# A change to a kernel

A Trainium2 kernel in raw Bass. Each change is traced through the code before it is run; then its result is given, and at the end why.

## The inputs

The reference program's inputs, by name, type and shape:

~~~text
x: float32 [128, 32, 512]
cond_128: float32 [128, 128]
L0_cond_W0: float32 [128, 128]
L0_cond_b0: float32 [128]
L0_cond_W1: float32 [128, 128]
L0_cond_b1: float32 [128]
L0_cond_W2: float32 [128, 8]
L0_cond_b2: float32 [8]
L0_cond_weight: float32 [8, 32, 32, 1]
L0_cond_bias_k: float32 [8, 32]
L0_ffn_W_base: float32 [512, 512]
L0_ffn_b_base: float32 [512]
L0_ffn_A_w: float32 [16, 512]
L0_ffn_B_w: float32 [512, 16]
L0_ffn_router_w: float32 [8, 512]
L0_ffn_cores: float32 [8, 16, 16]
~~~

## The kernel

This version passes the check below. Parts that the changes do not touch are left out, as marked.

~~~python
from contextlib import ExitStack
import concourse.bass as bass
from concourse import mybir
F32 = mybir.dt.float32
F32R = mybir.dt.float32r
ALU = mybir.AluOpType
ACT = mybir.ActivationFunctionType
AX_X = mybir.AxisListType.X
P = 128
WARM = {"start": 8, "condT": 2, "h1": 3, "h2": 1}
def adaln_ffn(nc, x, cond, W0, b0, W1, b1, W2, b2, weight, bias_k, W_base, b_base, A_w, B_w,
              router_w, cores, out):
    BATCH, CH, D = x.shape
    KC = W2.shape[1]
    O = W_base.shape[0]
    E, R, _ = cores.shape
    SPT = P // CH
    TILES = BATCH * CH // P
    PAIRS = TILES // 2
    LAST = TILES - 1
    DC = D // P
    OH = O // 2
    OB = O // P
    SM = R + E
    COLS = (OH + SM, OH)
    SCALING = 2.0
    KO = KC * CH
    KCH = KO // P
    SK = SPT * KC
    assert E * R == P and O == DC * P and D % P == 0 and KO % P == 0 and TILES % 8 == 0 and BATCH == P
    assert DC == SPT and CH == 32
    HIGH, MIDDLE, LOW, BIAS = 0, 32, 64, 96
    NBIAS = 5
    XBUFS = 8
    OBUFS = 8
    RBUFS = 8
    TBUFS = 4
    UBUFS = 6
    ABUFS = 4
    EARLY = 2
    LOW_DVE = 3
    S0 = 4
    LATE = TILES - 2
# ... lines 44 to 46 left out
    with ExitStack() as ctx:
        def sb(name, shape, dt=F32):
            return ctx.enter_context(nc.sbuf_tensor(name, shape, dt))
        def ps(name, shape):
            return ctx.enter_context(nc.psum_tensor(name, shape, F32))
        def sem(name):
            return ctx.enter_context(nc.semaphore(name))
        ident = sb("ident", [P, P])
        one = sb("one", [P, 1])
        gelu_one = sb("gelu_one", [P, 1])
        exp_one = sb("exp_one", [P, 1])
        ones_row = sb("ones_row", [1, P])
        cond_sb = sb("cond_sb", [P, P])
        condT = sb("condT", [P, P])
        W0_sb = sb("W0_sb", [P, P])
        W1_sb = sb("W1_sb", [P, P])
        W2_sb = sb("W2_sb", [P, KC])
        b0_col = sb("b0_col", [P, 1])
        b1_col = sb("b1_col", [P, 1])
        b2_row = sb("b2_row", [1, KC])
        h1T = sb("h1T", [P, P])
        h2T = sb("h2T", [P, P])
        cnmax = sb("cnmax", [P, 1])
# ... lines 70 to 80 left out
        attm = sb("attm", [SK, TILES])
        kwn = sb("kwn", [P, KCH, CH])
        kw4 = sb("kw4", [P, KCH, SPT, CH])
        kwrep = sb("kwrep", [P, KC, CH])
        kbrep = sb("kbrep", [SK, CH])
        kbblk = sb("kbblk", [SK, SPT, CH])
# ... lines 87 to 91 left out
        aggb_col = sb("aggb_col", [P, TILES])
# ... lines 93 to 97 left out
        cores_sb = sb("cores_sb", [P, R])
        WT_h = sb("WT_h", [P, DC, 2, COLS[0]], F32R)
        WT_l = sb("WT_l", [P, DC, 2, COLS[0]], F32R)
        wsum_s = sb("wsum_s", [P, SM])
# ... lines 102 to 104 left out
        wsum_a = sb("wsum_a", [SM, 1])
# ... lines 106 to 124 left out
        zT_l = sb("zT_l", [P, 2 * P], F32R)
        tail_s = sb("tail_s", [P, 2, 2, P], F32R)
        out_sb = sb("out_sb", [P, OBUFS, O])
        banks = ps("banks", [P, 7, 512])
        pz = ps("pz", [P, 512])
        R1, U0 = 4, 5
        xT_bank = (U0 + 1, 1)
        def xT_ps_of(t):
            return banks[:, xT_bank[t]].rearrange("p (c n) -> p c n", c=DC)
        w_banks = [banks[:, c] for c in range(OB)]
        arT = banks[:, R1, 0:DC * SM]
        kwrep_ps = banks[:, R1, 0:KO]
        attcol_ps = banks[:, R1, 0:TILES * KC]
        bwT = banks[0:2 * R, 3]
        wsumT = banks[0:OB, 2, 0:P]
        attm_ps = pz[0:SK, 0:TILES]
        aggb_col_ps = pz[:, P:P + TILES]
        aggb_row_ps = pz[0:TILES, 2 * P:3 * P]
        wsum_bc = pz[:, 3 * P:3 * P + SM]
        zT_ps_t = pz[:, 0:2 * P]
        mT_ps_t = pz[0:BIAS, 2 * P:4 * P]
        def u_no(t, h):
            if t >= LATE:
                return 2 * LATE + 1 + (t - LATE) + 2 * h
            return 2 * t + h + 1
        def u_bank(t, h):
            if t == 1:
                return h
            if t >= LATE:
                return U0 + (t - LATE + h) % 2
            return U0 + h
        def r1_bank(t):
            return {27: U0, 29: U0 + 1, 31: U0}.get(t, R1)
        halves = ((26, 0), (27, 0), (26, 1), (27, 1), (28, 1), (28, 0), (29, 0), (29, 1), (30, 0), (31, 0))
        HALVED = halves[0][0]
        def half_no(t, h):
            return halves.index((t, h)) + 1
        def u_ps_of(t, h):
            return banks[:, u_bank(t, h), 0:COLS[h]]
        ld_cond, ld_w0, ld_w1, ld_w2 = sem("ld_cond"), sem("ld_w0"), sem("ld_w1"), sem("ld_w2")
        ld_b0, ld_b1, ld_b2, ld_kw, ld_kb = sem("ld_b0"), sem("ld_b1"), sem("ld_b2"), sem("ld_kw"), sem("ld_kb")
        ld_ar, ld_bw, ld_bb = sem("ld_ar"), sem("ld_bw"), sem("ld_bb")
        ld_wb = [sem(f"ld_wb{c}") for c in range(OB)]
        ld_cores = sem("ld_cores")
        ld_x = [sem(f"ld_x{j}") for j in range(XBUFS)]
        ld_r = [sem(f"ld_r{j}") for j in range(RBUFS // 2)]
        stored = [sem(f"stored{j}") for j in range(OBUFS)]
        rows_back, tail_rows = sem("rows_back"), sem("tail_rows")
        one_set, ones_set, zeros_set, w0_h_ok = sem("one_set"), sem("ones_set"), sem("zeros_set"), sem("w0_h_ok")
        masks_ok, sel4_ok, sel_ok, kw4_ok = sem("masks_ok"), sem("sel4_ok"), sem("sel_ok"), sem("kw4_ok")
        kwrep_ps_ok, kwrep_ok, kbblk_ok = sem("kwrep_ps_ok"), sem("kwrep_ok"), sem("kbblk_ok")
        ident_ok, tail_s_set = sem("ident_ok"), sem("tail_s_set")
        condT_ps, condT_ok = sem("condT_ps"), sem("condT_ok")
        h1_ps, h1_ok, h2_ps, h2_ok = sem("h1_ps"), sem("h1_ok"), sem("h2_ps"), sem("h2_ok")
        clog_ps, cnmax_ok, cexp_ok = sem("clog_ps"), sem("cnmax_ok"), sem("cexp_ok")
        crinv_ok, att_t_ok, att_s_ok = sem("crinv_ok"), sem("att_t_ok"), sem("att_s_ok")
        attcol_ps_ok, attcol_ok, attm_ps_ok, attm_ok = (
            sem("attcol_ps_ok"), sem("attcol_ok"), sem("attm_ps_ok"), sem("attm_ok"))
        term_ok, half_ok, quarter_ok, mixed_ok = sem("term_ok"), sem("half_ok"), sem("quarter_ok"), sem("mixed_ok")
        ablk_ok, ah_ok, al_ok = sem("ablk_ok"), sem("ah_ok"), sem("al_ok")
        aggb_ps, aggb_hl_ok, aggb_col_ok = sem("aggb_ps"), sem("aggb_hl_ok"), sem("aggb_col_ok")
        arT_ps, arT_h_ok, arT_l_ok = sem("arT_ps"), sem("arT_h_ok"), sem("arT_l_ok")
        wT_ps, wT_h_ok, wT_l_ok = sem("wT_ps"), sem("wT_h_ok"), sem("wT_l_ok")
        wsum_d_ok, wsum_act_ok, wsum_a_ok, wsum_bc_ps, wsum_ps = (
            sem("wsum_d_ok"), sem("wsum_act_ok"), sem("wsum_a_ok"), sem("wsum_bc_ps"), sem("wsum_ps"))
        wsum_h_ok, wsum_l_ok, wsum_s_ok, sbias_ok, sbias_p_ok = (
            sem("wsum_h_ok"), sem("wsum_l_ok"), sem("wsum_s_ok"), sem("sbias_ok"), sem("sbias_p_ok"))
        bb_h_ok, bb_l_ok = sem("bb_h_ok"), sem("bb_l_ok")
        bwT_ps, bwT_h_ok, bwT_l_ok = sem("bwT_ps"), sem("bwT_h_ok"), sem("bwT_l_ok")
        core_h_ok, core_l_ok = sem("core_h_ok"), sem("core_l_ok")
        xT_ps, xT_ok, xT_h_ok, xT_ld_ok, xT_lp_ok = (
            sem("xT_ps"), sem("xT_ok"), sem("xT_h_ok"), sem("xT_ld_ok"), sem("xT_lp_ok"))
# ... lines 197 to 204 left out
        def wait_past(eng, semaphore, n):
            if n > 0:
                eng.wait_ge(semaphore, n)
        def wait_low_x(eng, t):
            if t < LOW_DVE:
                eng.wait_ge(xT_ld_ok, t + 2)
            else:
                eng.wait_ge(xT_lp_ok, t - LOW_DVE + 1)
        @block.sync
        def _(sp):
            def load_wb(c):
                sp.dma_start(Wb_sb[:, c, :], W_base[c * P:(c + 1) * P, :]).then_inc(ld_wb[c], 16)
            def load_x(t):
                sp.dma_start(x_sb[:, t % XBUFS, :], x_t[t]).then_inc(ld_x[t % XBUFS], 16)
            def load_r(j):
                t, slot = 2 * j + EARLY, 2 * j % RBUFS * SPT
                wait_past(sp, xT_ok, 2 * j + 2 - RBUFS)
                for q in range(DC):
                    sp.dma_start(x_re[q * CH:(q + 1) * CH, slot:slot + 2 * SPT],
                                 x_q[q][:, t * SPT:(t + 2) * SPT]).then_inc(ld_r[j % (RBUFS // 2)], 16)
            sp.dma_start(cond_sb[:], cond).then_inc(ld_cond, 16)
            sp.dma_start(W0_sb[:], W0).then_inc(ld_w0, 16)
            sp.dma_start(W1_sb[:], W1).then_inc(ld_w1, 16)
            sp.dma_start(ar_sb[0:R, :], A_w).then_inc(ld_ar, 16)
            sp.dma_start(ar_sb[R:SM, :], router_w).then_inc(ld_ar, 16)
            load_wb(0)
            load_wb(1)
            load_x(0)
            load_wb(2)
            load_wb(3)
            load_x(1)
            for j in range(RBUFS // 2):
                load_r(j)
            sp.wait_ge(aggb_hl_ok, 2)
            for r, part in enumerate((0, 1, 0)):
                sp.dma_start(bias_rows[BIAS + r:BIAS + r + 1, :],
                             aggb_hl[:, part, :].bitcast(F32)).then_inc(rows_back, 16)
            sp.wait_ge(zeros_set, 1)
            sp.wait_ge(bb_l_ok, 1)
            sp.dma_start(tail_w[BIAS + 3:BIAS + NBIAS, :].bitcast(F32),
# ... lines 245 to 256 left out
            for t in range(TILES):
                if t < HALVED:
                    sp.wait_ge(final_ok, t + 1)
                elif t < LATE:
                    sp.wait_ge(final_half_ok, max(half_no(t, 0), half_no(t, 1)))
                else:
                    sp.wait_ge(final_half_ok, half_no(t, 0))
# ... lines 264 to 273 left out
            for j in range(OBUFS):
                sp.wait_ge(stored[j], 16 * (TILES // OBUFS + (1 if j == LAST % OBUFS else 0)))
        @block.gpsimd
        def _(pool):
            def low_x(t):
                pool.wait_ge(xT_h_ok, t + 1)
                pool.tensor_tensor(xT_l[:, t % TBUFS], xT[:, t % 2], xT_h[:, t % TBUFS].bitcast(F32),
                                   ALU.subtract).then_inc(xT_lp_ok, 1)
            def mixing_terms(p):
                flat = term[:].rearrange("p n k o -> p n (k o)")
# ... lines 284 to 296 left out
            def mixing_blocks(p):
                pool.wait_ge(mixed_ok, p + 1)
                wait_past(pool, al_ok, p)
                pool.tensor_tensor(ablk[:], term[:, :, 0:1, :].to_broadcast([P, 2, SPT, CH]),
                                   bmask[:].unsqueeze(1).unsqueeze(3).to_broadcast([P, 2, SPT, CH]),
                                   ALU.mult).then_inc(ablk_ok, 1)
            def mixing_matrices(p):
                mixing_terms(p)
                mixing_blocks(p)
            def low_matrices(p):
                pool.wait_ge(ah_ok, p + 1)
                pool.tensor_tensor(A_l[:, p % ABUFS].rearrange("p n t -> p (n t)"),
                                   ablk[:].rearrange("p n s o -> p (n s o)"),
                                   A_h[:, p % ABUFS].rearrange("p n t -> p (n t)").bitcast(F32),
                                   ALU.subtract).then_inc(al_ok, 1)
            def bias_rows_of(p):
                if p == 0:
                    pool.wait_ge(rows_back, 16 * 3)
                wait_past(pool, tail_ps, 2 * p - 2)
                pool.tensor_copy(tail_s[BIAS:BIAS + 3, p % 2].rearrange("p n t -> p (n t)"),
                                 bias_rows[BIAS:BIAS + 3, p * 2 * P:(p + 1) * 2 * P]).then_inc(brow_ok, 1)
            pool.memset(ident[:], 0.0).then_inc(ident_ok, 1)
            pool.wait_ge(ident_ok, 1)
            pool.affine_select(out=ident[:], in_=ident[:], compare_op=ALU.not_equal, fill=1.0, base=0,
                               pattern=[[-1, P]], channel_multiplier=1).then_inc(ident_ok, 1)
            pool.dma_start(kwn[:], weight.rearrange("(c k) o i one -> (k o) c (i one)", c=KCH)).then_inc(ld_kw, 16)
            pool.dma_start(kbrep[:], bias_k.unsqueeze(0).to_broadcast([SPT, KC, CH])).then_inc(ld_kb, 16)
            pool.dma_start(bb_row[:], b_base.unsqueeze(0)).then_inc(ld_bb, 16)
            pool.memset(core_h[:].bitcast(F32), 0.0)
            pool.memset(core_hl[:].bitcast(F32), 0.0)
            pool.memset(tail_w[:].bitcast(F32), 0.0).then_inc(zeros_set, 1)
            pool.wait_ge(zeros_set, 1)
            pool.memset(tail_s[BIAS:P].bitcast(F32), 1.0).then_inc(tail_s_set, 1)
            pool.wait_ge(tail_s_set, 1)
            pool.wait_ge(ld_kw, 16)
            pool.tensor_copy(kw4[:], kwn[:].unsqueeze(2).to_broadcast([P, KCH, SPT, CH])).then_inc(kw4_ok, 1)
            pool.wait_ge(kw4_ok, 1)
            pool.wait_ge(ld_kb, 16)
            pool.wait_ge(masks_ok, 3)
            pool.tensor_tensor(kbblk[:], kbrep[:].unsqueeze(1).to_broadcast([SK, SPT, CH]),
                               skmask[:].unsqueeze(2).to_broadcast([SK, SPT, CH]), ALU.mult).then_inc(kbblk_ok, 1)
            pool.wait_ge(kbblk_ok, 1)
            pool.wait_ge(ld_bb, 16)
            pool.tensor_copy(bb_hl[0:1, 0, :], bb_row[:]).then_inc(bb_h_ok, 1)
            pool.wait_ge(bb_h_ok, 1)
            pool.tensor_tensor(bb_hl[0:1, 1, :], bb_row[:], bb_hl[0:1, 0, :].bitcast(F32),
                               ALU.subtract).then_inc(bb_l_ok, 1)
            pool.wait_ge(bb_l_ok, 1)
            for n in range(2):
                pool.dma_start(Bw_sb[:, :, n, :], B_w.rearrange("(c p) r -> p c r", p=P)).then_inc(ld_bw, 16)
            pool.dma_start(cores_sb[:], cores.rearrange("e r q -> (e r) q")).then_inc(ld_cores, 16)
            pool.wait_ge(kwrep_ok, 1)
            pool.wait_ge(attcol_ok, 1)
            mixing_matrices(0)
            low_matrices(0)
            pool.wait_ge(al_ok, 1)
            mixing_terms(1)
            pool.wait_ge(mixed_ok, 2)
            low_x(3)
            pool.wait_ge(xT_lp_ok, 1)
            mixing_blocks(1)
            pool.wait_ge(ablk_ok, 2)
            low_x(4)
            pool.wait_ge(xT_lp_ok, 2)
            low_matrices(1)
            pool.wait_ge(al_ok, 2)
            low_x(5)
            pool.wait_ge(xT_lp_ok, 3)
            bias_rows_of(0)
            pool.wait_ge(brow_ok, 1)
            pool.wait_ge(wsum_s_ok, 1)
            pool.wait_ge(aggb_col_ok, 1)
            pool.tensor_tensor(sbias[:, S0:TILES], aggb_col[:, S0:TILES].unsqueeze(2).to_broadcast([P, TILES - S0, SM]),
                               wsum_s[:].unsqueeze(1).to_broadcast([P, TILES - S0, SM]), ALU.mult).then_inc(sbias_p_ok, 1)
            pool.wait_ge(sbias_p_ok, 1)
            for p in range(2, PAIRS):
                pool.wait_ge(brow_ok, p - 1)
                mixing_matrices(p)
                if p < PAIRS - 1:
                    pool.wait_ge(ablk_ok, p + 1)
                    low_x(2 * p + 2)
                    pool.wait_ge(xT_lp_ok, 2 * p)
                    low_matrices(p)
                    pool.wait_ge(al_ok, p + 1)
                    low_x(2 * p + 3)
                    pool.wait_ge(xT_lp_ok, 2 * p + 1)
                else:
                    low_matrices(p)
# ... lines 385 to 389 left out
        def _(pe):
            def product(t, h, c0=0, c1=DC):
                if c0 > 0:
                    pass
                elif t == 0:
                    pe.wait_ge(wT_l_ok, DC // 2 * (h + 1))
                    if h == 0:
                        pe.wait_ge(arT_l_ok, 1)
                elif t == 2:
                    pe.wait_ge(u_l_ok, u_no(0, h))
                elif t >= LATE:
                    if h == 0:
                        pe.wait_ge(u_l_ok, u_no(LATE - 1, t - LATE))
                    elif t == LATE:
                        pe.wait_ge(u_l_ok, u_no(LAST, 0))
                    else:
                        pe.wait_ge(final_half_ok, half_no(27, 1))
                elif t > 2:
                    pe.wait_ge(u_l_ok, u_no(t - 1, h))
                if c0 == 0 and h == 0 and t > 0:
                    wait_low_x(pe, t)
                for c in range(c0, c1):
                    if t == 0 and h == 0:
                        pe.wait_ge(xT_ld_ok, c // (DC // 2) + 1)
                    for n, (a, w) in enumerate(((xT_h, WT_h), (xT_h, WT_l), (xT_l, WT_h))):
                        last = pe.matmul(u_ps_of(t, h), a[:, t % TBUFS, c, :], w[:, c, h, 0:COLS[h]],
                                         start=(c == 0 and n == 0), stop=(c == DC - 1 and n == 2))
                if c1 == DC:
                    last.then_inc(u_ps, 1)
            def mix(t, h, bank):
                pe.wait_ge(u_l_ok, u_no(t, h))
                pe.wait_ge(al_ok, t // 2 + 1)
                a, n = t // 2 % ABUFS, t % 2
                for m, (left, right) in enumerate(((A_h, u_h), (A_h, u_l), (A_l, u_h))):
                    last = pe.matmul(banks[:, bank, 0:COLS[h]], left[:, a, n, :], right[:, t % UBUFS, h, 0:COLS[h]],
                                     start=(m == 0), stop=(m == 2))
                return last
            def mix_first(t):
                if t < 2:
                    pe.wait_ge(u_l_ok, u_no(1, t))
                elif t == 2:
                    pe.wait_ge(wsum_l_ok, 1)
                elif t == 3:
                    pe.wait_ge(bwT_l_ok, 1)
                if t >= LATE:
                    pe.wait_ge(final_half_ok, half_no(t - 4, 0))
                else:
                    wait_past(pe, final_ok, t - 3)
                mix(t, 0, t % 4).then_inc(mix_ps, 1)
# ... lines 439 to 454 left out
            def z_transposes(p):
                wait_past(pe, mT_l_ok, p)
                for n in range(2):
                    pe.wait_ge(z_ok, 2 * p + n + 1)
                    pe.transpose(zT_ps_t[:, n * P:(n + 1) * P], z[:, n].rearrange("p e r -> p (e r)"),
                                 ident[:]).then_inc(zT_ps, 1)
            def core_pair(p):
                if p == 0:
                    pe.wait_ge(core_l_ok, 1)
                pe.wait_ge(zT_l_ok, p + 1)
                pe.matmul(mT_ps_t, core_hl[:], zT_h[:], start=True, stop=False)
                pe.matmul(mT_ps_t, core_h[:], zT_l[:], start=False, stop=True).then_inc(mT_ps, 1)
            def tail(t):
                if t == 0:
                    pe.wait_ge(tail_rows, 64)
                    pe.wait_ge(bwT_l_ok, 1)
                pe.wait_ge(brow_ok, t // 2 + 1)
                pe.wait_ge(mT_l_ok, t // 2 + 1)
                for h, bank in enumerate((t % 4, r1_bank(t))):
                    last = pe.matmul(banks[:, bank, 0:OH], tail_s[:, t // 2 % 2, t % 2, :],
                                     tail_w[:, h * OH:(h + 1) * OH], start=False, stop=True, skip_group_check=True)
                    if t == LAST and h == 0:
                        last.then_inc(tail_ps, 1)
                last.then_inc(tail_ps, 1)
            def keep_busy(n):
                for _ in range(n):
                    pe.transpose(banks[:, U0, 0:P], ident[:], ident[:])
            def transposes_w(c):
                pe.wait_ge(ld_wb[c], 16)
                for k in range(DC):
                    last = pe.transpose(w_banks[c][:, k * P:(k + 1) * P],
                                        Wb_sb[:, c].rearrange("p (d k) -> p k d", k=DC)[:, k, :], ident[:])
                last.then_inc(wT_ps, 1)
            def transposes_x(t):
                pe.wait_ge(ld_x[t], 16)
                if t == 1:
                    pe.wait_ge(wT_l_ok, 2)
                for k in range(DC):
                    last = pe.transpose(xT_ps_of(t)[:, k, :], x_sb[:, t].rearrange("p (d k) -> p k d", k=DC)[:, k, :],
                                        ident[:])
                last.then_inc(xT_ps, 1)
            pe.wait_ge(ident_ok, 2)
            keep_busy(WARM["start"])
            pe.wait_ge(ld_cond, 16)
            pe.transpose(pz[:, 0:P], cond_sb[:], ident[:]).then_inc(condT_ps, 1)
            keep_busy(WARM["condT"])
            pe.wait_ge(ld_w0, 16)
            pe.wait_ge(condT_ok, 1)
            pe.matmul(pz[:, P:2 * P], W0_sb[:], condT[:], start=True, stop=True).then_inc(h1_ps, 1)
            keep_busy(WARM["h1"])
            pe.wait_ge(ld_w1, 16)
            pe.wait_ge(h1_ok, 1)
            pe.matmul(pz[:, 0:P], W1_sb[:], h1T[:], start=True, stop=True).then_inc(h2_ps, 1)
            keep_busy(WARM["h2"])
            transposes_w(0)
            transposes_w(1)
            pe.wait_ge(ld_w2, 16)
            pe.wait_ge(ld_b2, 16)
            pe.wait_ge(ones_set, 1)
            pe.wait_ge(h2_ok, 1)
            pe.matmul(pz[:, P:P + KC], h2T[:], W2_sb[:], start=True, stop=False)
            pe.matmul(pz[:, P:P + KC], ones_row[:], b2_row[:], start=False, stop=True).then_inc(clog_ps, 1)
            pe.wait_ge(ld_ar, 32)
            for k in range(DC):
                last = pe.transpose(arT[:, k * SM:(k + 1) * SM],
                                    ar_sb[:].rearrange("p (d k) -> p k d", k=DC)[:, k, :], ident[0:SM, 0:SM])
            last.then_inc(arT_ps, 1)
            transposes_x(0)
            pe.wait_ge(kw4_ok, 1)
            pe.wait_ge(arT_l_ok, 1)
            for c in range(KCH):
                last = pe.transpose(kwrep_ps[:, c * P:(c + 1) * P], kw4[:, c].rearrange("p s i -> p (s i)"), ident[:])
            last.then_inc(kwrep_ps_ok, 1)
            transposes_w(2)
            pe.wait_ge(cexp_ok, 1)
            pe.wait_ge(wsum_a_ok, 1)
            pe.matmul(wsum_bc, wsum_a[:].to_broadcast([SM, P]), ident[0:SM, 0:SM],
                      start=True, stop=True).then_inc(wsum_bc_ps, 1)
            product(0, 0)
            pe.wait_ge(sel_ok, 1)
            pe.wait_ge(kwrep_ok, 1)
            pe.wait_ge(att_t_ok, 1)
            pe.matmul(attcol_ps, sel[:].rearrange("p s i -> p (s i)"), att_t[:].rearrange("p t k -> p (t k)"),
                      start=True, stop=True).then_inc(attcol_ps_ok, 1)
            transposes_w(3)
            transposes_x(1)
            product(0, 1)
            pe.wait_ge(wsum_s_ok, 1)
            pe.wait_ge(att_s_ok, 1)
            pe.matmul(attm_ps, att_s[:].rearrange("p s k -> p (s k)"), tmask[:],
                      start=True, stop=True).then_inc(attm_ps_ok, 1)
            product(1, 0)
            pe.wait_ge(attm_ok, 1)
            pe.wait_ge(kbblk_ok, 1)
            pe.matmul(aggb_col_ps, kbblk[:].rearrange("p s o -> p (s o)"), attm[:], start=True, stop=True)
            pe.matmul(aggb_row_ps, attm[:], kbblk[:].rearrange("p s o -> p (s o)"),
                      start=True, stop=True).then_inc(aggb_ps, 1)
            product(1, 1)
            product(2, 0)
            mix_first(0)
            mix_first(1)
            product(2, 1)
            pe.wait_ge(ld_bw, 32)
            for c in range(OB):
                last = pe.transpose(bwT[:, c * P:(c + 1) * P],
                                    Bw_sb[:, c].rearrange("p n r -> p (n r)"), ident[:])
            last.then_inc(bwT_ps, 1)
            pe.wait_ge(wsum_d_ok, 1)
            pe.wait_ge(wsum_act_ok, 3)
            pe.transpose(wsumT, wsum_col[:], ident[:]).then_inc(wsum_ps, 1)
            product(3, 0)
            product(3, 1)
# ... lines 567 to 607 left out
        def _(act):
            def high_x(t):
                if t < EARLY:
                    act.wait_ge(xT_ps, t + 1)
                else:
                    act.wait_ge(xT_ok, t - EARLY + 1)
                if t >= TBUFS:
                    act.wait_ge(u_ps, u_no(t - TBUFS, 1))
                act.activation(xT_h[:, t % TBUFS], xT_ps_of(t) if t < EARLY else xT[:, t % 2],
                               ACT.Copy).then_inc(xT_h_ok, 1)
            def high_u(t, h):
                act.wait_ge(u_ps, u_no(t, h))
                wait_past(act, tail_ps, t - UBUFS + 1)
                act.activation(u_h[:, t % UBUFS, h, 0:COLS[h]], u_ps_of(t, h), ACT.Copy).then_inc(u_h_ok, 1)
            def high_matrices(p):
                act.wait_ge(ablk_ok, p + 1)
                wait_past(act, tail_ps, 2 * (p - ABUFS) + 2)
                act.activation(A_h[:, p % ABUFS].rearrange("p n t -> p (n t)"),
                               ablk[:].rearrange("p n s o -> p (n s o)"), ACT.Copy).then_inc(ah_ok, 1)
            def exps(t):
                p, n = t // 2, t % 2
                act.wait_ge(nmax_ok, p + 1)
                act.activation(eprob[:, n], small[:, n, R:SM], ACT.Exp, bias=nmax[:, n:n + 1],
                               accum_out=esum[:, n:n + 1]).then_inc(eprob_ok, 1)
            def high_zT(p):
                act.wait_ge(zT_ps, 2 * p + 2)
                act.activation(zT_h[:], zT_ps_t, ACT.Copy).then_inc(zT_h_ok, 1)
            def high_mT(p):
                act.wait_ge(mT_ps, p + 1)
                wait_past(act, tail_ps, 2 * p - 2)
                act.activation(tail_s[0:BIAS, p % 2].rearrange("p n t -> p (n t)"), mT_ps_t,
                               ACT.Copy).then_inc(mT_h_ok, 1)
            def high_w(c):
                act.wait_ge(wT_ps, c + 1)
                cols = slice(c % 2 * P, (c % 2 + 1) * P)
                act.activation(WT_h[:, :, c // 2, cols], w_banks[c].rearrange("p (k o) -> p k o", k=DC),
                               ACT.Copy).then_inc(wT_h_ok, 1)
            def sum_w(c):
                act.wait_ge(ld_wb[c], 16)
                act.activation(scrap[:, c % 2], Wb_sb[:, c, :], ACT.Copy,
                               accum_out=wsum_col[:, c:c + 1]).then_inc(wsum_act_ok, 1)
            def final_second(t):
                act.wait_ge(tail_ps, t + 2 if t == LAST else t + 1)
                act.wait_ge(stored[t % OBUFS], 16 * (t // OBUFS))
                act.activation(out_sb[:, t % OBUFS, OH:O], banks[:, r1_bank(t), 0:OH],
                               ACT.Copy).then_inc(final_act_ok, 1)
            act.dma_start(b0_col[:], b0.unsqueeze(1)).then_inc(ld_b0, 16)
            act.dma_start(b1_col[:], b1.unsqueeze(1)).then_inc(ld_b1, 16)
            act.dma_start(W2_sb[:], W2).then_inc(ld_w2, 16)
            act.dma_start(b2_row[:], b2.unsqueeze(0)).then_inc(ld_b2, 16)
            act.wait_ge(one_set, 1)
            act.activation(gelu_one[:], one[:], ACT.Gelu)
            act.wait_ge(ld_b0, 16)
            act.wait_ge(h1_ps, 1)
            act.activation(h1T[:], pz[:, P:2 * P], ACT.Gelu, bias=b0_col[:, 0:1]).then_inc(h1_ok, 1)
            act.wait_ge(ld_b1, 16)
            act.wait_ge(h2_ps, 1)
            act.activation(h2T[:], pz[:, 0:P], ACT.Gelu, bias=b1_col[:, 0:1]).then_inc(h2_ok, 1)
            act.activation(exp_one[:], one[:], ACT.Exp)
            high_w(1)
            act.wait_ge(arT_ps, 1)
            act.activation(WT_h[:, :, 0, OH:OH + SM], arT.rearrange("p (c s) -> p c s", c=DC),
                           ACT.Copy).then_inc(arT_h_ok, 1)
            act.wait_ge(cnmax_ok, 1)
            act.activation(cexp[:], pz[:, P:P + KC], ACT.Exp, bias=cnmax[:, 0:1],
                           accum_out=csum[:, 0:1]).then_inc(cexp_ok, 1)
            high_x(0)
            act.wait_ge(kwrep_ps_ok, 1)
            act.activation(kwrep[:].rearrange("p k o -> p (k o)"), kwrep_ps, ACT.Copy).then_inc(kwrep_ok, 1)
            high_w(2)
            sum_w(1)
            high_u(0, 0)
            act.wait_ge(attcol_ps_ok, 1)
            act.activation(attcol[:].rearrange("p t k -> p (t k)"), attcol_ps, ACT.Copy).then_inc(attcol_ok, 1)
            high_w(3)
            high_x(1)
            high_u(0, 1)
            act.wait_ge(attm_ps_ok, 1)
            act.activation(attm[:], attm_ps, ACT.Copy).then_inc(attm_ok, 1)
            sum_w(2)
            high_x(2)
            high_u(1, 0)
            high_matrices(0)
            sum_w(3)
            high_u(1, 1)
            high_x(3)
            high_u(2, 0)
            act.wait_ge(ld_cores, 16)
            act.wait_ge(zeros_set, 1)
            for core in (core_h, core_hl):
                act.activation(core[:].rearrange("p (n c) -> p n c", n=3)[:, :, 0:R],
                               cores_sb[:].unsqueeze(1).to_broadcast([P, 3, R]), ACT.Copy).then_inc(core_h_ok, 1)
            exps(0)
            exps(1)
# ... lines 702 to 708 left out
            act.wait_ge(wsum_ps, 1)
            act.activation(wsum_hl[:, 0, :], wsumT, ACT.Copy).then_inc(wsum_h_ok, 1)
            high_matrices(1)
            high_u(3, 1)
# ... lines 713 to 745 left out
        def _(dve):
            def low(out_, whole, high):
                return dve.tensor_tensor(out_, whole, high.bitcast(F32), ALU.subtract)
            def transpose_x(t):
                j, slot = (t - EARLY) // 2, (t - EARLY) % RBUFS * SPT
                dve.wait_ge(ld_r[j % (RBUFS // 2)], 16 * DC * (j // (RBUFS // 2) + 1))
                if t >= EARLY + 2:
                    dve.wait_ge(xT_h_ok, t - 1)
                    wait_low_x(dve, t - 2)
                dve.transpose(xT[:, t % 2].rearrange("p c (s i) -> p c s i", s=SPT),
                              x_re[:, slot:slot + SPT].rearrange("p s (d c) -> p c s d", c=DC)).then_inc(xT_ok, 1)
            def low_x(t):
                dve.wait_ge(xT_h_ok, t + 1)
                if t == 0:
                    for c in (0, DC // 2):
                        low(xT_l[:, t, c:c + DC // 2], xT_ps_of(t)[:, c:c + DC // 2],
                            xT_h[:, t, c:c + DC // 2]).then_inc(xT_ld_ok, 1)
                else:
                    low(xT_l[:, t], xT_ps_of(t) if t < EARLY else xT[:, t % 2], xT_h[:, t]).then_inc(xT_ld_ok, 1)
            def low_u(t, h):
                dve.wait_ge(u_h_ok, u_no(t, h))
                low(u_l[:, t % UBUFS, h, 0:COLS[h]], u_ps_of(t, h), u_h[:, t % UBUFS, h, 0:COLS[h]]).then_inc(u_l_ok, 1)
            def small_columns(p):
                wait_past(dve, z_ok, 2 * p)
                dve.wait_ge(mix_ps, 2 * p + 2)
                if p == 0:
                    dve.wait_ge(sbias_ok, 1)
                elif p == S0 // 2:
                    dve.wait_ge(sbias_p_ok, 1)
                b = 2 * p % 4
                dve.tensor_tensor(small[:], banks[:, b:b + 2, OH:OH + SM], sbias[:, 2 * p:2 * p + 2, :],
                                  ALU.add).then_inc(small_ok, 1)
                dve.wait_ge(small_ok, p + 1)
                dve.tensor_reduce(nmax[:], small[:, :, R:SM], AX_X, ALU.max, negate=True).then_inc(nmax_ok, 1)
            def routed(p):
                dve.wait_ge(eprob_ok, 2 * p + 2)
                dve.reciprocal(rinv[:], esum[:]).then_inc(rinv_ok, 1)
                wait_past(dve, zT_ps, 2 * p)
                dve.wait_ge(rinv_ok, p + 1)
                for n in range(2):
                    dve.scalar_tensor_tensor(out=z[:, n], in0=small[:, n, 0:R].unsqueeze(1).to_broadcast([P, E, R]),
                                             scalar=rinv[:, n:n + 1],
                                             in1=eprob[:, n].unsqueeze(2).to_broadcast([P, E, R]),
                                             op0=ALU.mult, op1=ALU.mult).then_inc(z_ok, 1)
            def low_zT(p):
                dve.wait_ge(zT_h_ok, p + 1)
                low(zT_l[:], zT_ps_t, zT_h[:]).then_inc(zT_l_ok, 1)
            def low_mT(p):
                dve.wait_ge(mT_h_ok, p + 1)
                rows = tail_s[MIDDLE:MIDDLE + R, p % 2].rearrange("p n t -> p (n t)")
                low(rows, mT_ps_t[MIDDLE:MIDDLE + R, :], rows).then_inc(mT_l_ok, 1)
            def final(t):
                dve.wait_ge(ld_x[t % XBUFS], 16 * (t // XBUFS + 1))
                wait_past(dve, stored[t % OBUFS], 16 * (t // OBUFS))
                dve.wait_ge(tail_ps, t + 1)
                dve.tensor_tensor(out_sb[:, t % OBUFS, :].rearrange("p (h o) -> p h o", h=2),
                                  banks[:, t % 4:r1_bank(t) + 1:r1_bank(t) - t % 4, 0:OH],
                                  x_sb[:, t % XBUFS, :].rearrange("p (h o) -> p h o", h=2),
                                  ALU.add).then_inc(final_ok, 1)
            def final_half(t, h):
                dve.wait_ge(ld_x[t % XBUFS], 16 * (t // XBUFS + 1))
                dve.wait_ge(stored[t % OBUFS], 16 * (t // OBUFS))
                dve.wait_ge(tail_ps, t + 1)
                cols = slice(h * OH, (h + 1) * OH)
                dve.tensor_tensor(out_sb[:, t % OBUFS, cols], banks[:, (t % 4, r1_bank(t))[h], 0:OH],
                                  x_sb[:, t % XBUFS, cols], ALU.add).then_inc(final_half_ok, 1)
            def low_w(c):
                if c == 0:
                    dve.wait_ge(w0_h_ok, 1)
                else:
                    dve.wait_ge(wT_h_ok, c)
                cols = slice(c % 2 * P, (c % 2 + 1) * P)
                low(WT_l[:, :, c // 2, cols], w_banks[c].rearrange("p (k o) -> p k o", k=DC),
                    WT_h[:, :, c // 2, cols]).then_inc(wT_l_ok, 1)
            def sum_w(c):
                dve.wait_ge(ld_wb[c], 16)
                dve.tensor_reduce(wsum_col[:, c:c + 1], Wb_sb[:, c, :], AX_X, ALU.add).then_inc(wsum_d_ok, 1)
            dve.memset(one[:], 1.0).then_inc(one_set, 1)
            dve.memset(ones_row[:], 1.0).then_inc(ones_set, 1)
            dve.wait_ge(ident_ok, 2)
            dve.tensor_reduce(sel4[:], ident[:].rearrange("p (t s) -> p s t", s=SPT), AX_X, ALU.add).then_inc(sel4_ok, 1)
            dve.tensor_reduce(tmask[:], ident[:].rearrange("p (t s) -> p t s", s=SPT), AX_X, ALU.add).then_inc(masks_ok, 1)
            dve.tensor_reduce(bmask[:], ident[:].rearrange("p (s o) -> p s o", s=SPT), AX_X, ALU.add).then_inc(masks_ok, 1)
            dve.tensor_reduce(skmask[:], ident[0:SK, 0:SK].rearrange("p (s k) -> p s k", s=SPT), AX_X,
                              ALU.add).then_inc(masks_ok, 1)
            dve.wait_ge(sel4_ok, 1)
            dve.tensor_copy(sel[:], sel4[:].unsqueeze(2).to_broadcast([P, SPT, CH])).then_inc(sel_ok, 1)
            dve.wait_ge(condT_ps, 1)
            dve.tensor_copy(condT[:], pz[:, 0:P]).then_inc(condT_ok, 1)
            dve.wait_ge(ld_ar, 32)
            dve.tensor_reduce(wsum_a[:], ar_sb[:], AX_X, ALU.add).then_inc(wsum_a_ok, 1)
            sum_w(0)
            dve.wait_ge(wT_ps, 1)
            dve.tensor_copy(WT_h[:, :, 0, 0:P], w_banks[0].rearrange("p (k o) -> p k o", k=DC)).then_inc(w0_h_ok, 1)
            low_w(0)
            dve.wait_ge(clog_ps, 1)
            dve.tensor_reduce(cnmax[:], pz[:, P:P + KC], AX_X, ALU.max, negate=True).then_inc(cnmax_ok, 1)
            low_w(1)
            dve.wait_ge(arT_h_ok, 1)
            low(WT_l[:, :, 0, OH:OH + SM], arT.rearrange("p (c s) -> p c s", c=DC),
                WT_h[:, :, 0, OH:OH + SM]).then_inc(arT_l_ok, 1)
            low_x(0)
            dve.wait_ge(cexp_ok, 1)
            dve.reciprocal(crinv[:], csum[:]).then_inc(crinv_ok, 1)
            dve.wait_ge(crinv_ok, 1)
            dve.wait_ge(masks_ok, 3)
            dve.scalar_tensor_tensor(out=att_t[:], in0=cexp[:].unsqueeze(1).to_broadcast([P, TILES, KC]),
                                     scalar=crinv[:, 0:1], in1=tmask[:].unsqueeze(2).to_broadcast([P, TILES, KC]),
                                     op0=ALU.mult, op1=ALU.mult).then_inc(att_t_ok, 1)
            low_w(2)
            dve.scalar_tensor_tensor(out=att_s[:], in0=cexp[:].unsqueeze(1).to_broadcast([P, SPT, KC]),
                                     scalar=crinv[:, 0:1], in1=sel4[:].unsqueeze(2).to_broadcast([P, SPT, KC]),
                                     op0=ALU.mult, op1=ALU.mult).then_inc(att_s_ok, 1)
            dve.wait_ge(wsum_bc_ps, 1)
            dve.tensor_copy(wsum_s[:], wsum_bc).then_inc(wsum_s_ok, 1)
            low_u(0, 0)
            low_w(3)
            low_x(1)
            transpose_x(2)
            low_u(0, 1)
            low_x(2)
            low_u(1, 0)
            transpose_x(3)
            dve.wait_ge(aggb_ps, 1)
            dve.tensor_copy(aggb_col[:], aggb_col_ps).then_inc(aggb_col_ok, 1)
            dve.wait_ge(wsum_s_ok, 1)
            dve.wait_ge(aggb_col_ok, 1)
            dve.tensor_tensor(sbias[:, 0:S0], aggb_col[:, 0:S0].unsqueeze(2).to_broadcast([P, S0, SM]),
                              wsum_s[:].unsqueeze(1).to_broadcast([P, S0, SM]), ALU.mult).then_inc(sbias_ok, 1)
            low_u(1, 1)
            dve.tensor_copy(aggb_hl[:, 0, :], aggb_row_ps).then_inc(aggb_hl_ok, 1)
            dve.wait_ge(aggb_hl_ok, 1)
            low(aggb_hl[:, 1, :], aggb_row_ps, aggb_hl[:, 0, :]).then_inc(aggb_hl_ok, 1)
            low_u(2, 0)
            small_columns(0)
            transpose_x(4)
            low_u(2, 1)
            routed(0)
            dve.wait_ge(bwT_h_ok, 2)
            dve.scalar_tensor_tensor(out=tail_w[LOW:LOW + R, :], in0=bwT[0:R], scalar=SCALING,
                                     in1=tail_w[HIGH:HIGH + R, :].bitcast(F32),
                                     op0=ALU.mult, op1=ALU.subtract).then_inc(bwT_l_ok, 1)
            dve.wait_ge(wsum_h_ok, 1)
            low(wsum_hl[:, 1, :], wsumT, wsum_hl[:, 0, :]).then_inc(wsum_l_ok, 1)
            low_u(3, 0)
            transpose_x(5)
            low_zT(0)
            low_u(3, 1)
            dve.wait_ge(core_h_ok, 2)
            low(core_hl[:, R:2 * R], cores_sb[:], core_h[:, 0:R]).then_inc(core_l_ok, 1)
            transpose_x(6)
            for p in range(2, PAIRS - 1):
# ... lines 898 to 933 left out
_INS = ['x', 'cond_128', 'L0_cond_W0', 'L0_cond_b0', 'L0_cond_W1', 'L0_cond_b1', 'L0_cond_W2', 'L0_cond_b2',
        'L0_cond_weight', 'L0_cond_bias_k', 'L0_ffn_W_base', 'L0_ffn_b_base', 'L0_ffn_A_w', 'L0_ffn_B_w',
        'L0_ffn_router_w', 'L0_ffn_cores']
def kernel(**inputs):
# ... lines 938 to 943 left out
    for name in _INS:
        a = _np.ascontiguousarray(inputs[name])
        arrays[f"in_{name}_dram"] = a
        args.append(nc.dram_tensor(f"in_{name}_dram", a.shape, _mybir.dt.from_np(a.dtype), kind="ExternalInput").ap())
    out = nc.dram_tensor("out_0_dram", inputs['x'].shape, _mybir.dt.float32, kind="ExternalOutput").ap()
# ... lines 949 to 952 left out
~~~

## The check

Each version is built for the chip and then run in the instruction-level simulator with its race detector on. The run must end, and the outputs must be finite and agree with the reference within bounds. A version can fail by a data race, a semaphore race, a deadlock, NaN or inf, wrong values, a read of memory that it has not written, or a refusal by the build. The simulator fills memory that was never written with NaN and refuses most reads of bytes that still belong to an earlier tile.

## Change 1, to the kernel above

~~~diff
--- before.py
+++ after.py
@@ -7,7 +7,7 @@
 ACT = mybir.ActivationFunctionType
 AX_X = mybir.AxisListType.X
 P = 128
-WARM = {"start": 8, "condT": 2, "h1": 3, "h2": 1}
+WARM = {"start": 8, "condT": 2, "h1": 3}
 def adaln_ffn(nc, x, cond, W0, b0, W1, b1, W2, b2, weight, bias_k, W_base, b_base, A_w, B_w,
               router_w, cores, out):
     BATCH, CH, D = x.shape
@@ -128,10 +128,10 @@
         banks = ps("banks", [P, 7, 512])
         pz = ps("pz", [P, 512])
         R1, U0 = 4, 5
-        xT_bank = (U0 + 1, 1)
+        xT_bank = (U0 + 1, 3)
         def xT_ps_of(t):
             return banks[:, xT_bank[t]].rearrange("p (c n) -> p c n", c=DC)
-        w_banks = [banks[:, c] for c in range(OB)]
+        w_banks = [banks[:, b] for b in (0, 1, 2, 1)]
         arT = banks[:, R1, 0:DC * SM]
         kwrep_ps = banks[:, R1, 0:KO]
         attcol_ps = banks[:, R1, 0:TILES * KC]
@@ -144,6 +144,8 @@
         zT_ps_t = pz[:, 0:2 * P]
         mT_ps_t = pz[0:BIAS, 2 * P:4 * P]
         def u_no(t, h):
+            if t < 2:
+                return 1 + t + 2 * h
             if t >= LATE:
                 return 2 * LATE + 1 + (t - LATE) + 2 * h
             return 2 * t + h + 1
@@ -170,7 +172,7 @@
         ld_r = [sem(f"ld_r{j}") for j in range(RBUFS // 2)]
         stored = [sem(f"stored{j}") for j in range(OBUFS)]
         rows_back, tail_rows = sem("rows_back"), sem("tail_rows")
-        one_set, ones_set, zeros_set, w0_h_ok = sem("one_set"), sem("ones_set"), sem("zeros_set"), sem("w0_h_ok")
+        one_set, ones_set, zeros_set = sem("one_set"), sem("ones_set"), sem("zeros_set")
         masks_ok, sel4_ok, sel_ok, kw4_ok = sem("masks_ok"), sem("sel4_ok"), sem("sel_ok"), sem("kw4_ok")
         kwrep_ps_ok, kwrep_ok, kbblk_ok = sem("kwrep_ps_ok"), sem("kwrep_ok"), sem("kbblk_ok")
         ident_ok, tail_s_set = sem("ident_ok"), sem("tail_s_set")
@@ -182,7 +184,8 @@
             sem("attcol_ps_ok"), sem("attcol_ok"), sem("attm_ps_ok"), sem("attm_ok"))
         term_ok, half_ok, quarter_ok, mixed_ok = sem("term_ok"), sem("half_ok"), sem("quarter_ok"), sem("mixed_ok")
         ablk_ok, ah_ok, al_ok = sem("ablk_ok"), sem("ah_ok"), sem("al_ok")
-        aggb_ps, aggb_hl_ok, aggb_col_ok = sem("aggb_ps"), sem("aggb_hl_ok"), sem("aggb_col_ok")
+        aggb_ps, aggb_row_ps_ok, aggb_hl_ok, aggb_col_ok = (
+            sem("aggb_ps"), sem("aggb_row_ps_ok"), sem("aggb_hl_ok"), sem("aggb_col_ok"))
         arT_ps, arT_h_ok, arT_l_ok = sem("arT_ps"), sem("arT_h_ok"), sem("arT_l_ok")
         wT_ps, wT_h_ok, wT_l_ok = sem("wT_ps"), sem("wT_h_ok"), sem("wT_l_ok")
         wsum_d_ok, wsum_act_ok, wsum_a_ok, wsum_bc_ps, wsum_ps = (
@@ -230,9 +233,9 @@
             load_wb(0)
             load_wb(1)
             load_x(0)
+            load_x(1)
             load_wb(2)
             load_wb(3)
-            load_x(1)
             for j in range(RBUFS // 2):
                 load_r(j)
             sp.wait_ge(aggb_hl_ok, 2)
@@ -342,9 +345,9 @@
             pool.tensor_tensor(bb_hl[0:1, 1, :], bb_row[:], bb_hl[0:1, 0, :].bitcast(F32),
                                ALU.subtract).then_inc(bb_l_ok, 1)
             pool.wait_ge(bb_l_ok, 1)
+            pool.dma_start(cores_sb[:], cores.rearrange("e r q -> (e r) q")).then_inc(ld_cores, 16)
             for n in range(2):
                 pool.dma_start(Bw_sb[:, :, n, :], B_w.rearrange("(c p) r -> p c r", p=P)).then_inc(ld_bw, 16)
-            pool.dma_start(cores_sb[:], cores.rearrange("e r q -> (e r) q")).then_inc(ld_cores, 16)
             pool.wait_ge(kwrep_ok, 1)
             pool.wait_ge(attcol_ok, 1)
             mixing_matrices(0)
@@ -360,8 +363,6 @@
             pool.wait_ge(xT_lp_ok, 2)
             low_matrices(1)
             pool.wait_ge(al_ok, 2)
-            low_x(5)
-            pool.wait_ge(xT_lp_ok, 3)
             bias_rows_of(0)
             pool.wait_ge(brow_ok, 1)
             pool.wait_ge(wsum_s_ok, 1)
@@ -369,6 +370,8 @@
             pool.tensor_tensor(sbias[:, S0:TILES], aggb_col[:, S0:TILES].unsqueeze(2).to_broadcast([P, TILES - S0, SM]),
                                wsum_s[:].unsqueeze(1).to_broadcast([P, TILES - S0, SM]), ALU.mult).then_inc(sbias_p_ok, 1)
             pool.wait_ge(sbias_p_ok, 1)
+            low_x(5)
+            pool.wait_ge(xT_lp_ok, 3)
             for p in range(2, PAIRS):
                 pool.wait_ge(brow_ok, p - 1)
                 mixing_matrices(p)
@@ -487,8 +490,6 @@
                 last.then_inc(wT_ps, 1)
             def transposes_x(t):
                 pe.wait_ge(ld_x[t], 16)
-                if t == 1:
-                    pe.wait_ge(wT_l_ok, 2)
                 for k in range(DC):
                     last = pe.transpose(xT_ps_of(t)[:, k, :], x_sb[:, t].rearrange("p (d k) -> p k d", k=DC)[:, k, :],
                                         ident[:])
@@ -505,51 +506,50 @@
             pe.wait_ge(ld_w1, 16)
             pe.wait_ge(h1_ok, 1)
             pe.matmul(pz[:, 0:P], W1_sb[:], h1T[:], start=True, stop=True).then_inc(h2_ps, 1)
-            keep_busy(WARM["h2"])
-            transposes_w(0)
-            transposes_w(1)
-            pe.wait_ge(ld_w2, 16)
-            pe.wait_ge(ld_b2, 16)
-            pe.wait_ge(ones_set, 1)
-            pe.wait_ge(h2_ok, 1)
-            pe.matmul(pz[:, P:P + KC], h2T[:], W2_sb[:], start=True, stop=False)
-            pe.matmul(pz[:, P:P + KC], ones_row[:], b2_row[:], start=False, stop=True).then_inc(clog_ps, 1)
             pe.wait_ge(ld_ar, 32)
             for k in range(DC):
                 last = pe.transpose(arT[:, k * SM:(k + 1) * SM],
                                     ar_sb[:].rearrange("p (d k) -> p k d", k=DC)[:, k, :], ident[0:SM, 0:SM])
             last.then_inc(arT_ps, 1)
+            transposes_w(0)
+            transposes_w(1)
             transposes_x(0)
+            pe.wait_ge(ld_w2, 16)
+            pe.wait_ge(ld_b2, 16)
+            pe.wait_ge(ones_set, 1)
+            pe.wait_ge(h2_ok, 1)
+            pe.wait_ge(wsum_a_ok, 1)
+            pe.matmul(pz[:, P:P + KC], h2T[:], W2_sb[:], start=True, stop=False)
+            pe.matmul(pz[:, P:P + KC], ones_row[:], b2_row[:], start=False, stop=True)
+            pe.matmul(wsum_bc, wsum_a[:].to_broadcast([SM, P]), ident[0:SM, 0:SM],
+                      start=True, stop=True).then_inc(clog_ps, 1)
             pe.wait_ge(kw4_ok, 1)
             pe.wait_ge(arT_l_ok, 1)
             for c in range(KCH):
                 last = pe.transpose(kwrep_ps[:, c * P:(c + 1) * P], kw4[:, c].rearrange("p s i -> p (s i)"), ident[:])
             last.then_inc(kwrep_ps_ok, 1)
+            transposes_x(1)
+            product(0, 0)
             transposes_w(2)
-            pe.wait_ge(cexp_ok, 1)
-            pe.wait_ge(wsum_a_ok, 1)
-            pe.matmul(wsum_bc, wsum_a[:].to_broadcast([SM, P]), ident[0:SM, 0:SM],
-                      start=True, stop=True).then_inc(wsum_bc_ps, 1)
-            product(0, 0)
             pe.wait_ge(sel_ok, 1)
             pe.wait_ge(kwrep_ok, 1)
             pe.wait_ge(att_t_ok, 1)
             pe.matmul(attcol_ps, sel[:].rearrange("p s i -> p (s i)"), att_t[:].rearrange("p t k -> p (t k)"),
                       start=True, stop=True).then_inc(attcol_ps_ok, 1)
             transposes_w(3)
-            transposes_x(1)
-            product(0, 1)
+            product(1, 0)
             pe.wait_ge(wsum_s_ok, 1)
             pe.wait_ge(att_s_ok, 1)
             pe.matmul(attm_ps, att_s[:].rearrange("p s k -> p (s k)"), tmask[:],
                       start=True, stop=True).then_inc(attm_ps_ok, 1)
-            product(1, 0)
+            product(0, 1)
             pe.wait_ge(attm_ok, 1)
             pe.wait_ge(kbblk_ok, 1)
-            pe.matmul(aggb_col_ps, kbblk[:].rearrange("p s o -> p (s o)"), attm[:], start=True, stop=True)
-            pe.matmul(aggb_row_ps, attm[:], kbblk[:].rearrange("p s o -> p (s o)"),
+            pe.matmul(aggb_col_ps, kbblk[:].rearrange("p s o -> p (s o)"), attm[:],
                       start=True, stop=True).then_inc(aggb_ps, 1)
             product(1, 1)
+            pe.wait_ge(aggb_col_ok, 1)
+            pe.transpose(aggb_row_ps, aggb_col[:], ident[:]).then_inc(aggb_row_ps_ok, 1)
             product(2, 0)
             mix_first(0)
             mix_first(1)
@@ -663,34 +663,33 @@
             act.wait_ge(ld_b1, 16)
             act.wait_ge(h2_ps, 1)
             act.activation(h2T[:], pz[:, 0:P], ACT.Gelu, bias=b1_col[:, 0:1]).then_inc(h2_ok, 1)
-            act.activation(exp_one[:], one[:], ACT.Exp)
-            high_w(1)
             act.wait_ge(arT_ps, 1)
             act.activation(WT_h[:, :, 0, OH:OH + SM], arT.rearrange("p (c s) -> p c s", c=DC),
                            ACT.Copy).then_inc(arT_h_ok, 1)
+            high_w(0)
+            high_w(1)
+            high_x(0)
+            act.activation(exp_one[:], one[:], ACT.Exp)
             act.wait_ge(cnmax_ok, 1)
             act.activation(cexp[:], pz[:, P:P + KC], ACT.Exp, bias=cnmax[:, 0:1],
                            accum_out=csum[:, 0:1]).then_inc(cexp_ok, 1)
-            high_x(0)
-            act.wait_ge(kwrep_ps_ok, 1)
-            act.activation(kwrep[:].rearrange("p k o -> p (k o)"), kwrep_ps, ACT.Copy).then_inc(kwrep_ok, 1)
+            high_x(1)
+            high_u(0, 0)
             high_w(2)
-            sum_w(1)
-            high_u(0, 0)
             act.wait_ge(attcol_ps_ok, 1)
             act.activation(attcol[:].rearrange("p t k -> p (t k)"), attcol_ps, ACT.Copy).then_inc(attcol_ok, 1)
             high_w(3)
-            high_x(1)
-            high_u(0, 1)
+            sum_w(1)
+            high_u(1, 0)
             act.wait_ge(attm_ps_ok, 1)
             act.activation(attm[:], attm_ps, ACT.Copy).then_inc(attm_ok, 1)
+            high_x(2)
+            high_u(0, 1)
+            high_matrices(0)
             sum_w(2)
-            high_x(2)
-            high_u(1, 0)
-            high_matrices(0)
-            sum_w(3)
             high_u(1, 1)
             high_x(3)
+            sum_w(3)
             high_u(2, 0)
             act.wait_ge(ld_cores, 16)
             act.wait_ge(zeros_set, 1)
@@ -810,10 +809,7 @@
                 dve.tensor_tensor(out_sb[:, t % OBUFS, cols], banks[:, (t % 4, r1_bank(t))[h], 0:OH],
                                   x_sb[:, t % XBUFS, cols], ALU.add).then_inc(final_half_ok, 1)
             def low_w(c):
-                if c == 0:
-                    dve.wait_ge(w0_h_ok, 1)
-                else:
-                    dve.wait_ge(wT_h_ok, c)
+                dve.wait_ge(wT_h_ok, c + 1)
                 cols = slice(c % 2 * P, (c % 2 + 1) * P)
                 low(WT_l[:, :, c // 2, cols], w_banks[c].rearrange("p (k o) -> p k o", k=DC),
                     WT_h[:, :, c // 2, cols]).then_inc(wT_l_ok, 1)
@@ -835,16 +831,17 @@
             dve.wait_ge(ld_ar, 32)
             dve.tensor_reduce(wsum_a[:], ar_sb[:], AX_X, ALU.add).then_inc(wsum_a_ok, 1)
             sum_w(0)
-            dve.wait_ge(wT_ps, 1)
-            dve.tensor_copy(WT_h[:, :, 0, 0:P], w_banks[0].rearrange("p (k o) -> p k o", k=DC)).then_inc(w0_h_ok, 1)
-            low_w(0)
-            dve.wait_ge(clog_ps, 1)
-            dve.tensor_reduce(cnmax[:], pz[:, P:P + KC], AX_X, ALU.max, negate=True).then_inc(cnmax_ok, 1)
-            low_w(1)
             dve.wait_ge(arT_h_ok, 1)
             low(WT_l[:, :, 0, OH:OH + SM], arT.rearrange("p (c s) -> p c s", c=DC),
                 WT_h[:, :, 0, OH:OH + SM]).then_inc(arT_l_ok, 1)
+            low_w(0)
+            low_w(1)
             low_x(0)
+            dve.wait_ge(clog_ps, 1)
+            dve.tensor_reduce(cnmax[:], pz[:, P:P + KC], AX_X, ALU.max, negate=True).then_inc(cnmax_ok, 1)
+            dve.tensor_copy(wsum_s[:], wsum_bc).then_inc(wsum_s_ok, 1)
+            dve.wait_ge(kwrep_ps_ok, 1)
+            dve.tensor_copy(kwrep[:].rearrange("p k o -> p (k o)"), kwrep_ps).then_inc(kwrep_ok, 1)
             dve.wait_ge(cexp_ok, 1)
             dve.reciprocal(crinv[:], csum[:]).then_inc(crinv_ok, 1)
             dve.wait_ge(crinv_ok, 1)
@@ -852,27 +849,26 @@
             dve.scalar_tensor_tensor(out=att_t[:], in0=cexp[:].unsqueeze(1).to_broadcast([P, TILES, KC]),
                                      scalar=crinv[:, 0:1], in1=tmask[:].unsqueeze(2).to_broadcast([P, TILES, KC]),
                                      op0=ALU.mult, op1=ALU.mult).then_inc(att_t_ok, 1)
-            low_w(2)
+            low_x(1)
             dve.scalar_tensor_tensor(out=att_s[:], in0=cexp[:].unsqueeze(1).to_broadcast([P, SPT, KC]),
                                      scalar=crinv[:, 0:1], in1=sel4[:].unsqueeze(2).to_broadcast([P, SPT, KC]),
                                      op0=ALU.mult, op1=ALU.mult).then_inc(att_s_ok, 1)
-            dve.wait_ge(wsum_bc_ps, 1)
-            dve.tensor_copy(wsum_s[:], wsum_bc).then_inc(wsum_s_ok, 1)
             low_u(0, 0)
+            low_w(2)
             low_w(3)
-            low_x(1)
             transpose_x(2)
+            low_u(1, 0)
+            low_x(2)
             low_u(0, 1)
-            low_x(2)
-            low_u(1, 0)
-            transpose_x(3)
             dve.wait_ge(aggb_ps, 1)
             dve.tensor_copy(aggb_col[:], aggb_col_ps).then_inc(aggb_col_ok, 1)
+            transpose_x(3)
             dve.wait_ge(wsum_s_ok, 1)
             dve.wait_ge(aggb_col_ok, 1)
             dve.tensor_tensor(sbias[:, 0:S0], aggb_col[:, 0:S0].unsqueeze(2).to_broadcast([P, S0, SM]),
                               wsum_s[:].unsqueeze(1).to_broadcast([P, S0, SM]), ALU.mult).then_inc(sbias_ok, 1)
             low_u(1, 1)
+            dve.wait_ge(aggb_row_ps_ok, 1)
             dve.tensor_copy(aggb_hl[:, 0, :], aggb_row_ps).then_inc(aggb_hl_ok, 1)
             dve.wait_ge(aggb_hl_ok, 1)
             low(aggb_hl[:, 1, :], aggb_row_ps, aggb_hl[:, 0, :]).then_inc(aggb_hl_ok, 1)
@@ -881,13 +877,13 @@
             transpose_x(4)
             low_u(2, 1)
             routed(0)
+            low_u(3, 0)
             dve.wait_ge(bwT_h_ok, 2)
             dve.scalar_tensor_tensor(out=tail_w[LOW:LOW + R, :], in0=bwT[0:R], scalar=SCALING,
                                      in1=tail_w[HIGH:HIGH + R, :].bitcast(F32),
                                      op0=ALU.mult, op1=ALU.subtract).then_inc(bwT_l_ok, 1)
             dve.wait_ge(wsum_h_ok, 1)
             low(wsum_hl[:, 1, :], wsumT, wsum_hl[:, 0, :]).then_inc(wsum_l_ok, 1)
-            low_u(3, 0)
             transpose_x(5)
             low_zT(0)
             low_u(3, 1)
~~~

### Trace

1. The diff, hunk by hunk.
- `WARM` loses "h2".
- `xT_bank` becomes (6, 3). `w_banks` becomes banks 0, 1, 2, 1.
- `u_no` for t < 2 becomes 1 + t + 2h.
- `w0_h_ok` goes and `aggb_row_ps_ok` appears.
- The SP queue loads x(1) earlier, and the Pool queue loads `cores_sb` earlier.
- Pool moves `low_x(5)` behind `sbias_p_ok`.
- `transposes_x(1)` loses its `wT_l_ok` wait.
- PE order changes: arT is first, `wsum_bc` joins the clog group under `clog_ps`, and products run (0,0), (1,0), (0,1), (1,1). `aggb_row_ps` is now a transpose of `aggb_col`.
- ACT takes `high_w(0)` and gives `kwrep` to DVE. Its queue is reordered.
- DVE is reordered: `low_w` waits `c + 1`, `wsum_s` is copied directly after `cnmax`, and `low_u(3, 0)` moves ahead of `bwT`.

2. u numbering. The new counts are (0,0)=1, (1,0)=2, (0,1)=3, (1,1)=4, then (2,0)=5. PE, `high_u` and `low_u` all use exactly that order. `high_x(4)` waits `u_no(0, 1)` = 3, and both products reading slot 0 are done by then. `high_x(5)` waits for 4, `product(2, 1)` for 3, and `mix_first(1)` for 4. From t = 2 to t = 29 the formula is unchanged, and LATE has its own branch. All agree.

3. Bank 1 reuse. Does `transposes_w(3)` overwrite w(1) before it is read? PE first passes `product(0, 0)`, which waits `wT_l_ok` for 2. That count follows `low_w(1)`, which itself waits `wT_h_ok` 2, so ACT and DVE have both left bank 1. `product(1, 1)` then writes bank 1 after `product(0, 1)` waited `wT_l_ok` for 4. `product(1, 0)` writes bank 0, freed by the same count of 2.

4. Bank 3. x(1) is its first occupant, so losing the wait costs nothing. `bwT` arrives later, after `product(1, 0)` waited `xT_ld_ok` for 3, and that increment is `low_x(1)` itself. Bank 6 passes from x(0) to u(0,1) after `xT_ld_ok` 2. Bank 2 passes from w(2) to `wsumT` after `wT_l_ok` 4.

5. Bank 4. arT is read by ACT and then by DVE (`arT_h_ok`). kwrep waits `arT_l_ok`, and attcol waits `kwrep_ok`, now set by the DVE copy. Pool reads `kwrep` behind that same count. Closed.

6. Removed waits and names. `high_w` runs for c = 0..3, so `wT_h_ok` reaches 4 and `low_w(c)` waits c + 1 correctly. `wsum_bc_ps` has no printed waiter left. The three clog-group matmuls complete in program order, so one increment covers them. The third's `start=True` clears bits of a finished group only, not its data.

7. aggb_row. The transpose takes `aggb_col` [128, 32] to [32, 128] in fp32, matching `pz[0:TILES, 2 * P:3 * P]`. It waits `aggb_col_ok`, so the source is written and DVE's read of the pz bank has ended. The value equals the former product. DVE waits `aggb_row_ps_ok` before reading.

8. Deadlock, first trips. PE reaches clog after x(0) and needs `wsum_a_ok`, which DVE gives early. DVE then needs `kwrep_ps_ok`, for which PE needs `kw4_ok` (Pool) and `arT_l_ok` (already given). DVE's `cexp_ok` needs ACT past `high_x(0)`. `low_x(1)` needs `transposes_x(1)`, which has only a load wait. `low_w(3)` needs attcol on PE, which needs `att_t_ok`, issued earlier on DVE. `low_x(2)` needs ACT past attm; attm needs `product(1, 0)` and `att_s_ok`, both earlier. No cycle.

9. `low_u(3, 0)` now precedes the `bwT` and `wsum` lows. `product(3, 0)` needs `u_l_ok` 5 and `xT_lp_ok` 1, not those lows. ACT's `high_u(3, 0)` would lie in lines 702 to 708, which are left out. Pool's later `low_x(5)` waits `xT_h_ok` 6; the `sbias_p` work before it needs `rows_back`, `wsum_s_ok` and `aggb_col_ok`, none of which depends on `low_x(5)`. No cycle shows.

10. The pz bank with two readers. Formerly PE waited `cexp_ok` before writing `wsum_bc`, so DVE's `tensor_copy(wsum_s[:], wsum_bc)` necessarily followed ACT's `cexp`. Now both columns are ready at `clog_ps`. DVE issues `tensor_reduce(cnmax...)` with `cnmax_ok`, then at once reads `pz[:, 3 * P:...]`. ACT waits `cnmax_ok` and reads `pz[:, P:P + KC]` for Exp. Does any line order these two reads? DVE waits `cexp_ok` only later, after the kwrep copy, and ACT waits only `cnmax_ok`. Nothing orders them.

11. Both reads cover all 128 partitions of one bank. The Trainium skill's PSUM page says two different engines on one bank and quadrant collide, a ScalarE read with a VectorE read included, even at disjoint columns. The release of `cnmax_ok` makes the overlap likely. No data hazard exists between them, since both only read; a detector that tracks only accesses with a write would stay silent.

12. PE against that bank: the next PE write to pz is attm, behind `wsum_s_ok` and `att_s_ok`, the latter after `cexp_ok`. ACT's attm read finishes before aggb (`attm_ok`). These serialise by bank.

13. Weighing. Numbering, bank moves, waits and queue order all close. The one open place is step 10: ACT's `cexp` and DVE's `wsum_s` on pz with no order, a bank conflict that the removed `cexp_ok` wait used to prevent. The forecast is a PSUM bank conflict, with sizeable doubt, since both accesses are reads.

Verdict before the run: it fails with a data race (chance of passing: 49 in 100).

### Result

The version failed with a data race.

~~~text
PsumBankConflict: PSUM bank conflict (core 0): Activation READ(pz) and the earlier DVE READ(pz) both use PSUM bank 7, partitions 0-31, and nothing orders them: the earlier instruction is DVE instruction #17 and engine Activation is only synchronized with DVE instructions through #16.
Prior Instruction I-2800 : DVE TensorCopy out=[dt.float32@wsum_s_set:[[24, 128], [1, 24]]] in=[dt.float32@pz_set+384:[[512, 128], [1, 24]]]  update:S[wsum_s_ok]++1
Current Instruction I-2284 : ACT Activation wait:S[cnmax_ok]>=1 out=[dt.float32@cexp_set:[[8, 128], [1, 8]], dt.float32@csum_set:[[1, 128], [1, 1]]] in=[dt.float32@pz_set+128:[[512, 128], [1, 8]], dt.float32@cnmax_set:[[1, 128], [1, 1]], 1, 0] func=ActivationFunctionType.Exp  update:S[cexp_ok]++1
~~~

## Trying a fix

Step 10 found it: DVE #17, `tensor_copy(wsum_s[:], wsum_bc)`, and ACT's `cexp` read pz, bank 7, but `cnmax_ok` covers DVE only through #16. A repair can order the two reads; an ACT wait on `wsum_s_ok` does so without changing DVE's order.

~~~diff
--- before.py
+++ after.py
@@ -672,4 +672,5 @@
             act.activation(exp_one[:], one[:], ACT.Exp)
             act.wait_ge(cnmax_ok, 1)
+            act.wait_ge(wsum_s_ok, 1)
             act.activation(cexp[:], pz[:, P:P + KC], ACT.Exp, bias=cnmax[:, 0:1],
                            accum_out=csum[:, 0:1]).then_inc(cexp_ok, 1)
~~~

`wsum_s_ok` is raised by the DVE copy itself, so the Exp read starts after DVE has left bank 7. That copy needs only `clog_ps` and earlier DVE work, none of which waits for `cexp`, so no cycle arises. The count of 1 has a single producer. The next PE write there, attm, still waits for both readers. What remains is a second conflict hidden behind the first, perhaps in left-out lines. Chance of passing: 87 in 100.

The patched version passed the check.

The run confirms that the wait on `wsum_s_ok` orders the two reads and that no second fault shows; the patched version was not run on a chip. The patch cures the fault and keeps the reorder of change 1. It gives up the overlap of Exp with the `wsum_s` copy, which the bank forbids. A `dve.wait_ge(cexp_ok, 1)` ahead of the copy is another place to mend.

## Why change 1 failed

The rule is in the Trainium skill's PSUM page: two engines may not access one bank and quadrant at once, reads against reads and disjoint columns included. Before change 1, PE waited `cexp_ok` before it wrote `wsum_bc`, and DVE waited `wsum_bc_ps`, so the copy came after Exp.

The page measures `PSUM_COLLISION`, status 1004, with mostly wrong data in colliding reads, so a run on a chip would be harmed whenever the two reads overlap; that overlap is likely here, but it was not run on a chip.

The trace in hindsight. Steps 10 and 11 decided it, and both hold on the pair of reads and on the lost `cexp_ok` order.

Step 7's "DVE's read of the pz bank has ended" holds: `aggb_col_ok` is raised by the `aggb_col` copy, and DVE's earlier reads of `pz` stand before it in its queue.

Step 11 says that a detector tracking only accesses with a write "would stay silent"; the result shows that this detector is not of that kind, for it reports READ against READ. Step 13's "sizeable doubt" rested on the same point, though the PSUM page cited in step 11 already counts reads.

Step 9 rested partly on lines left out, as it says; step 6's "no printed waiter" is limited to the printed lines. The patched version passed, so no other fault that the check reports was hidden behind this one.

To carry over. When a change drops or moves a wait, or merges two PSUM results of one bank under one semaphore, check that every two accesses by different engines to one bank and quadrant have an order, reads against reads and disjoint columns included.
